# A change to a kernel

A Trainium2 kernel in raw Bass. Each change is traced through the code before it is run; then its result is given, and at the end why.

## The inputs

From the reference program:

~~~python
kernel_name = 'mk_seq_postln_d2_jaxref_r4_ad9d0a'
~~~

The reference program's inputs, by name, type and shape:

~~~text
L0_attn_x: float32 [2, 2048, 256]
L0_attn_ln1_g: float32 [256]
L0_attn_ln1_b: float32 [256]
L0_attn_in_proj_w: float32 [256, 1024]
L0_attn_conv_w: float32 [512, 1, 4]
L0_attn_conv_b: float32 [512]
L0_attn_x_proj_w: float32 [512, 32]
L0_attn_dt_proj_w: float32 [16, 512]
L0_attn_dt_proj_b: float32 [512]
L0_attn_A_log: float32 [512, 16]
L0_attn_D_skip: float32 [512]
L0_attn_out_proj_w: float32 [512, 256]
L0_attn_ln2_g: float32 [256]
L0_attn_ln2_b: float32 [256]
L0_attn_q_w: float32 [256, 256]
L0_attn_k_w: float32 [256, 64]
L0_attn_v_w: float32 [256, 64]
L0_attn_o_w: float32 [256, 256]
L0_attn_ln3_g: float32 [256]
L0_attn_ln3_b: float32 [256]
L0_attn_w1: float32 [256, 1024]
L0_attn_w2: float32 [1024, 256]
L0_attn_w3: float32 [256, 1024]
L0_ffn_centroids: float32 [8, 256]
L0_ffn_ln_g: float32 [256]
L0_ffn_ln_b: float32 [256]
L0_ffn_w1: float32 [8, 256, 1024]
L0_ffn_b1: float32 [8, 1024]
L0_ffn_w2: float32 [8, 1024, 256]
L0_ffn_b2: float32 [8, 256]
L1_attn_alpha: float32 []
L1_attn_Wq: float32 [256, 256]
L1_attn_bq: float32 [256]
L1_attn_Wk: float32 [256, 256]
L1_attn_bk: float32 [256]
L1_attn_Wv: float32 [256, 256]
L1_attn_bv: float32 [256]
L1_attn_W_o: float32 [16, 16, 16]
L1_attn_Wfc: float32 [256, 256]
L1_attn_bfc: float32 [256]
L1_ffn_w1: float32 [256, 1024]
L1_ffn_b1: float32 [1024]
L1_ffn_w2: float32 [1024, 256]
L1_ffn_b2: float32 [256]
~~~

## The kernel

This version passes the check below. Parts that the changes do not touch are left out, as marked.

~~~python
import math
from contextlib import ExitStack
import numpy as np
import concourse.bass as bass
from concourse import mybir
F32 = mybir.dt.float32
BF16 = mybir.dt.bfloat16
I32 = mybir.dt.int32
U32 = mybir.dt.uint32
ALU = mybir.AluOpType
ACT = mybir.ActivationFunctionType
AX = mybir.AxisListType
P = 128
B, L, D = 2, 2048, 256
# ... lines 15 to 18 left out
CH = 512
TPC = CH // P
NC = T // CH
EPS = 1e-5
DI, DS, DC = 512, 16, 4
ND = DI // P
H, DH = 16, 16
KV = 4
PAIRS = ((0, 0), (0, 1), (0, 2), (1, 0), (1, 1), (2, 0))
KS = len(PAIRS) * DH
KM = KS + 3
# ... lines 30 to 37 left out
        self.eng, self.sem, self.n = eng, sem, 0
# ... lines 39 to 49 left out
class Core:
    def __init__(self, nc, ctx, args, out):
        self.nc, self.ctx, self.a, self.out = nc, ctx, args, out
        sb = self.sb(ctx)
        self.X = sb("X", [P, NT, D], F32)
        self.WA = sb("WA", [P, WA_COLS], F32)
        self.WB = sb("WB", [P, WB_COLS], F32)
        self.ident = sb("ident", [P, P], F32)
        self.identb = sb("identb", [P, P], BF16)
# ... lines 59 to 62 left out
        self.slots = sb("slots", [P, NT], U32)
# ... lines 64 to 71 left out
    def sb(self, ctx):
        return lambda name, shape, dt: ctx.enter_context(self.nc.sbuf_tensor(name, shape, dt))
    def sem(self, name):
        self.stage_sems.append(
            self.nc.alloc_semaphore(name, num=self.first_sem + len(self.stage_sems)))
        return self.stage_sems[-1]
# ... lines 78 to 83 left out
        end = self.first_sem + len(self.stage_sems)
# ... lines 85 to 90 left out
def each_tile(eng, body, n=NT):
# ... lines 92 to 94 left out
def row_stats(dve, k, tile, rows=None):
# ... lines 96 to 98 left out
def variances(dve, k, chain, var_ready, first=0, n=NT):
# ... lines 100 to 110 left out
def inverse_roots(dve, k, chain, std_ready, turn, first=0, n=NT):
# ... lines 112 to 119 left out
def normalised(dve, k, out, tile, rows=None):
    rows = k.X[:, tile, :] if rows is None else rows
    one = tiles_of(tile, 1)
# ... lines 123 to 129 left out
MB = ND // HALF
CYCLE = HALF * DS
SLOTS = NC * CYCLE
RING, BRING = 4, 4
# ... lines 134 to 136 left out
        for kind, q, n in (("conv", c + 1, ND), ("out", c - 1, TPC // 2), ("bc", c + 1, 1),
                           ("turn", c + 2, KD), ("dt", c + 1, ND), ("xs", c + 2, ND),
                           ("gp", c + 2, ND)):
# ... lines 140 to 143 left out
    return sum(1 for i in range(g + 1) if i // CYCLE % (NC // B) != NC // B - 1)
# ... lines 145 to 147 left out
        sb = k.sb(ctx)
# ... lines 149 to 153 left out
        hh = k.WB[:, 0:4096].rearrange("p (u m n) -> p u m n", u=RING, m=MB)
# ... lines 155 to 190 left out
        def bank(kind, q, m=0):
            return PS[:, 5 + use[kind, q, m] % 3, :]
        def full(eng, kind, q, m=0):
            eng.wait_ge(w_full, use[kind, q, m] + 1)
        def freed(kind, q, m=0):
# ... lines 196 to 590 left out
NHP = H // 2
QB = 4
NJ = TPB // QB
NS = 2 * B
NQ = NS * NJ * 2
QRING, ORING = 4, 3
# ... lines 597 to 619 left out
RUNS = ((0, 3, 0), (48, 2, 1), (80, 1, 2))
# ... lines 621 to 624 left out
        rate, lead, build_lead, step = (4.2, 5, 5, 0.5) if causal else (2.0, 6, 6, 0.7)
        told, multiplied, projected, gap = (3, 6, 7, 0.7) if causal else (4.5, 8.5, 10, 0.9)
        span, apart = (12, (6, 18)) if causal else (9, (5, 10))
        self.windows, self.first = [], []
# ... lines 629 to 632 left out
        acts = []
# ... lines 634 to 637 left out
        at, when, ended, began, reached = float("inf"), [], {}, {}, {}
        for q, hh, w in reversed(maxima):
# ... lines 640 to 648 left out
        uses = []
# ... lines 650 to 658 left out
        need = []
# ... lines 660 to 663 left out
        end = float("inf")
        parts = ("q0", "r0", "q1", "r1", "k", "v") if causal else ("q0", "q1", "k0", "k1", "v0", "v1")
# ... lines 666 to 674 left out
        for kind, way in (("rows", 1), ("out", 1), (None, -1)):
# ... lines 676 to 686 left out
        self.use, self.item, self.source, ready = {}, {}, [], {}
# ... lines 688 to 713 left out
def stage_attention(k, causal):
    nc, a, X, PS = k.nc, k.a, k.X, k.PS
    nk = KV // 2 if causal else NHP
    tag = "g" if causal else "w"
    plan = Plan(causal)
    order, wins, first, use = plan.order, plan.windows, plan.first, plan.use
    per = 1 if causal else 2
    KRING = 2 * NJ if causal else NJ
    slots = 3 if causal else 4
# ... lines 723 to 725 left out
    with ExitStack() as ctx:
        sb = k.sb(ctx)
        QT = k.WB[0:KM, :].bitcast(BF16).rearrange("p (u h n) -> p u h n", u=QRING, h=NHP)
        o_w = k.WA[:, 0:4 * D].rearrange("p (g n) -> p g n", g=4)
        at = 4 * D
# ... lines 731 to 777 left out
        KT = sb(tag + "_KT", [KM, KRING, nk, CH], BF16)
        hT = sb(tag + "_hT", [P, 2, KD, CH], F32)
        raw = sb(tag + "_raw", [P, slots, CH], F32)
        parts = sb(tag + "_parts", [P, slots, 3, CH], BF16)
# ... lines 782 to 784 left out
        negm = sb(tag + "_negm", [P, 2, QB * 4], F32)
        mparts = sb(tag + "_mparts", [P, 2, 3, QB * 4], BF16)
        rowst = sb(tag + "_rowst", [3 * QB * 4, 2, P], BF16)
        d16 = sb(tag + "_d16", [P, ORING, QB * 4], F32)
        r16 = sb(tag + "_r16", [P, ORING, QB * 4], F32)
        def dram(name, shape, dt):
            return nc.dram_tensor(tag + name, shape, dt, kind="Internal").ap()
# ... lines 792 to 799 left out
        dm = dram("_dm", (2, 3 * QB * 4, P), BF16)
# ... lines 801 to 810 left out
        stored = [k.sem(f"{tag}_stored{i}") for i in range(slots)]
        built = [k.sem(f"{tag}_built{i}") for i in range(QRING)]
        rows_st, rows_in, den_st, den_in, inv_st, inv_in = (
            [k.sem(f"{tag}_{n}{i}") for i in range(2)]
            for n in ("rows_st", "rows_in", "den_st", "den_in", "inv_st", "inv_in"))
        N_BUILD = 2 * (len(PAIRS) if causal else len(RUNS)) + 1
# ... lines 817 to 820 left out
        def chunk(q):
            s, J, g = block_of(q)
            return NJ * s + J
        def region(s, c):
            return (NJ * s + c) % KRING
        def full(eng, *key):
            eng.wait_ge(w_full, use[key] + 1)
        def item(*key):
            return plan.item[key]
        def place(it, j):
            return 2 - j if not causal and plan.source[it][0][0] == "k" else j
        def item_rows(it):
            return 64 if causal and plan.source[it][0] == "k" else P
# ... lines 834 to 840 left out
        with nc.Block() as block:
            @block.sync
            def _(sp):
# ... lines 844 to 872 left out
                ones = a["c_ones"].rearrange("(one r) n -> one r n", one=1)
# ... lines 874 to 897 left out
                for what, *x in order:
                    if what == "store":
                        it, kind, b, c = x
                        sp.wait_ge(cast2, it + 1)
                        half = int(kind[1]) if len(kind) > 1 else 0
                        dst, n = (dk, min(P, 2 * nk * DH)) if kind[0] == "k" else (dq, P)
                        if causal:
                            dst = dst[b, :, n * half:n * half + n, CH * c:CH * c + CH]\
                                .rearrange("a p t -> p a t")
                        else:
                            dst = dst[b, half, c].rearrange("a d h t -> (d h) a t")
# ... lines 909 to 920 left out
                    elif what == "build":
                        u, = x
                        s, c = u // NJ, u % NJ
                        b, half = s // 2, s % 2
# ... lines 925 to 1002 left out
            def _(pool):
                if causal:
                    pool.memset(o_w, 0.0).then_inc(zeroed, 1)
                    pool.wait_ge(w_in, 16 * N_IN)
                    for j in range(2):
                        to, of = (slice(DH // 2 * i, DH // 2 * i + DH // 2) for i in (j, 1 - j))
# ... lines 1009 to 1032 left out
                for what, *x in order:
# ... lines 1034 to 1050 left out
                    elif what == "sum" and causal:
# ... lines 1052 to 1054 left out
                        now = raw[0:n, it % slots, :]
                        pool.tensor_tensor(now, now, turned_by[0:n, it % slots, :], ALU.add)\
                            .then_inc(summed, 1)
                    elif what == "rest":
# ... lines 1059 to 1061 left out
                        now = raw[0:n, it % slots, :]
# ... lines 1063 to 1071 left out
                    elif what == "parts":
                        q, = x
                        m, r = negm[:, 0, :], negm[:, 1, :]
                        to = mparts[:, q % 2, :, :]
# ... lines 1076 to 1189 left out
            def band_edge(dve, chain):
                dve.sem_inc(edge_asked, 1)
                dve.wait_ge(edge_told, 1)
                one = sig[:, 2:3]
# ... lines 1194 to 1214 left out
            def _(dve):
# ... lines 1216 to 1243 left out
                for what, *x in order:
# ... lines 1245 to 1295 left out
                    elif what == "use" and causal and x[0] in ("q0", "r0", "q1", "r1"):
# ... lines 1297 to 1302 left out
                        to = turned_by if rot else raw
# ... lines 1304 to 1336 left out
            def _(pe):
# ... lines 1338 to 1378 left out
                for what, *x in order:
# ... lines 1380 to 1439 left out
                    elif what == "use":
# ... lines 1441 to 1458 left out
                        elif kind in ("t0", "t1"):
                            _, b, c = x
                            kd = int(kind[1])
                            for j in range(QB):
                                t = TPB * b + QB * c + j
                                if causal:
                                    pe.wait_ge(hn_ready, QB * (NJ * b + c) + j + 1)
# ... lines 1466 to 1471 left out
                        else:
# ... lines 1473 to 1475 left out
                            for i, t in enumerate(tiles):
                                for kd in range(KD):
                                    mm = pe.matmul(PS[:, 7, n * i:n * i + n],
                                                   hT[:, x[2] % 2, kd, P * t:P * t + P],
                                                   v_w[:, kd, :],
                                                   start=(i == 0 and kd == 0),
# ... lines 1482 to 1492 stand in the diff
        for q in range(NQ):
            self.first.append(len(self.windows))
            self.windows += [(q, w) for w in turned[block_of(q)[1]]]
        self.first.append(len(self.windows))
        acts = []
# ... lines 1498 to 1500 left out
        at, when, ended, began = float("inf"), [], {}, {}
# ... lines 1502 to 1509 left out
        for m, ((q, w), n) in enumerate(zip(maxima, when)):
            early, late = (0.6, 0.65) if m and when[m - 1] == n else (-0.01, 0.24)
            acts += [(n + early, "max", 2 * m, q, 2, w), (n + late, "max", 2 * m + 1, q, 0, w)]
            self.last_max[q] = 2 * m + 1
# ... lines 1514 to 1520 stand in the diff
                     (closed + told + 0.1, "inv_out", q),
                     (closed + (told + multiplied) / 2 - 0.2, "inv_in", q),
                     (closed + multiplied, "mul", q)]
        need = []
        for u in range(NS * NJ):
            need.append(began[2 * u])
            acts.append((need[u] - build_lead, "build", u))
        end = float("inf")
# ... lines 1529 to 1535 stand in the diff
                uses.append((begin + i * span / 8, kind, b, c))
        taken, placed = [], []
        for kind, way in (("rows", 1), ("out", 1), (None, -1)):
            chosen = [x for x in uses if x[1] == kind or kind is None and
# ... lines 1540 to 1549 left out
        self.use, self.item, self.source, ready = {}, {}, [], {}
        for i, (at, *key) in enumerate(sorted(placed)):
# ... lines 1552 to 1556 left out
            if kind == "rows":
                acts.append((at + 2 * step, "rows_in", *key[1:]))
            if kind == "t0":
                acts.append((at - 4 * step, "hn", *key[1:]))
            if kind in ("r0", "r1", "k"):
# ... lines 1562 to 1569 stand in the diff
            assert ready[u // (2 * NJ), u % NJ] < p - build_lead
        self.order = [a[1:] for a in sorted(acts, key=lambda a: a[0])]
# ... lines 1572 to 1579 left out
def stage_causal_attention(k):
    nc, a, X, PS = k.nc, k.a, k.X, k.PS
# ... lines 1582 to 1593 stand in the diff
        at += KD * D
        r_w = k.WA[:, at:at + KD * D].rearrange("p (c n) -> p c n", c=KD)
        at += KD * D
        k_w = k.WA[:, at:at + KD * P].rearrange("p (c n) -> p c n", c=KD)
# ... lines 1598 to 1605 stand in the diff
        negmean = sb("g_negmean", [P, NT], F32)
        hn = sb("g_hn", [P, QB, D], F32)
        turned_by = sb("g_tb", [P, slots, CH], F32)
# ... lines 1609 to 1651 stand in the diff
            return PS[:, MAX_BANKS[i % 3], :]
        def full(eng, *key):
            eng.wait_ge(w_full, use[key] + 1)
        def emptied(eng, *key):
            i = ring[key]
            eng.wait_ge(bank_free[i % 3], i // 3 + 1)
        def item(*key):
            return plan.item[key]
        def item_rows(it):
# ... lines 1661 to 1667 stand in the diff
            return slice(t, t + 2)
        with nc.Block() as block:
            @block.sync
            def _(sp):
                def load(dst, src, **kw):
                    sp.dma_start(dst, src, **kw).then_inc(w_in, 16)
# ... lines 1674 to 1680 left out
                weight(q_w, "q_w")
                weight(k_w[:, :, 0:64], "k_w")
# ... lines 1683 to 1688 stand in the diff
                    load(o_w[rows_of(h, DH), :, :], wo[h])
                sp.wait_ge(rope_out, NJ)
                sp.dma_start(dc, pT[0:2 * DH, 0, :, :].rearrange("p c n -> p (c n)"))\
                    .then_inc(rope_st, 16)
                sp.wait_ge(rope_st, 16)
                for i in range(2):
# ... lines 1695 to 1707 stand in the diff
                        emptied(sp, "v", b, c)
                        sp.dma_start(dv[b, c], Vst[:, :, :, :]).then_inc(v_stored, 16)
                    elif what == "build":
# ... lines 1711 to 1746 stand in the diff
                        if q >= 2:
                            sp.wait_ge(normed, q - 1)
# ... lines 1749 to 1756 left out
                    elif what == "inv_out":
                        q, = x
                        sp.wait_ge(inv_done, q + 1)
                        sp.dma_start(dn[q % 4, 1].rearrange("h (i e) -> (h i) e", e=QB * 4),
                                     r16[:, q % ORING, :]).then_inc(inv_st[q % 2], 16)
                    elif what == "inv_in":
                        q, = x
                        sp.wait_ge(inv_st[q % 2], 16 * (q // 2 + 1))
                        for h in range(4):
                            sp.dma_start(rden[rows_of(h, 32), q % ORING, :],
                                         dn[q % 4, 1, h].unsqueeze(0).broadcast_to([32, CH]))\
                                .then_inc(inv_in[q % 2], 16)
            N_IN = n_in[0]
# ... lines 1770 to 1776 stand in the diff
                    for kd in range(KD):
                        q_in, q_out = (w[:, kd, :].rearrange("p (h d) -> p h d", d=DH)
# ... lines 1779 to 1782 left out
                        pool.tensor_copy(k_out[:, :, to], k_in[:, :, of]).then_inc(swapped, 1)
                pool.wait_ge(norm_ready, 1)
                for what, *x in order:
                    if what == "hn":
# ... lines 1787 to 1790 left out
                        for j in range(QB):
                            t = TPB * b + QB * c + j
                            pool.tensor_scalar(hn[:, j, :], X[:, t, :], negmean[:, t:t + 1],
                                               k.rstd[:, t:t + 1], ALU.add, ALU.mult)\
                                .then_inc(hn_ready, 1)
                    elif what == "sum":
                        it, = x
                        n = item_rows(it)
                        emptied(pool, *plan.source[it])
# ... lines 1800 to 1805 stand in the diff
                        if q >= ORING:
                            full(pool, "out", q - ORING, 1)
                        pool.tensor_tensor(On[:, q % ORING, :], Ot[:, q % ORING, :],
                                           rden[:, q % ORING, :], ALU.mult).then_inc(normed, 1)
            @block.scalar
            def _(act):
                finish_norm_act(act, k, var_ready, std_ready)
                for c in range(NJ):
                    act.wait_ge(rope_mm, c + 1)
                    act.activation(pT[0:2 * DH, 0, c, :], PS[0:2 * DH, c, :], ACT.Copy)\
                        .then_inc(rope_out, 1)
                act.wait_ge(rope_st, 16)
                act.wait_ge(w_in, 16 * N_IN)
                act.wait_ge(v_set, 2)
                act.preload_act_table(ACT.Exp)
                for what, *x in order:
                    if what == "turn":
                        n, pair = x
                        q, (j, at, width, _, _) = wins[n]
                        act.wait_ge(st, 2 * n + pair + 1)
                        if pair == 0 and n >= 2:
                            act.wait_ge(pv, n - 1)
                        act.activation(pT[:, n % 2, 2 * pair:2 * pair + 2, 0:width],
                                       PS[:, 2 * pair:2 * pair + 2, at:at + width],
                                       ACT.Exp, scale=DH ** -0.5).then_inc(ex, 1)
                    elif what == "pv":
                        n, = x
                        q = wins[n][0]
                        if n + 1 == first[q + 1]:
                            act.wait_ge(pv, n + 1)
                            if q >= ORING:
# ... lines 1837 to 1849 stand in the diff
                        act.activation(hT[:, side, kd, :], bank(i), ACT.Identity,
                                       scale=gb[:, 0, kd:kd + 1], bias=gb[:, 1, kd:kd + 1])\
                            .then_inc(bank_free[i % 3], 1)
                    elif what == "use" and x[0] == "v":
# ... lines 1854 to 1856 left out
                        if b or c:
                            act.wait_ge(v_stored, 16 * (NJ * b + c))
                        act.activation(Vst[:, :, :, 0:DH],
                                       bank(i)[:, 0:QB * 64].rearrange("p (t h d) -> p t h d",
                                                                       t=QB, d=DH), ACT.Copy)\
                            .then_inc(bank_free[i % 3], 1)
            @block.vector
            def _(dve):
# ... lines 1865 to 1868 left out
                dve.sem_inc(norm_ready, 1)
# ... lines 1870 to 1874 left out
                dve.wait_ge(cs_in, 16 * 2 * NHP)
                for what, *x in order:
                    if what == "max":
                        m, q, hh, (i, k0, width, m0, m_width, m_at) = x
                        for e in range(2):
                            r = ring["max", m] + e
                            dve.wait_ge(mx, 2 * m + e + 1)
                            scores = bank(r)[:, 0:width]
                            to = mxp[:, q % 6, i % QB, hh + e, k0 // CH:k0 // CH + 1]
# ... lines 1884 to 1890 left out
                            ins.then_inc(bank_free[r % 3], 1)
                    elif what == "parts":
                        q, = x
                        J = block_of(q)[1]
# ... lines 1895 to 1904 stand in the diff
                        q, = x
                        dve.wait_ge(den_in[q % 2], 16 * (q // 2 + 1))
                        dve.reciprocal(r16[:, q % ORING, :], d16[:, q % ORING, :])\
                            .then_inc(inv_done, 1)
                    elif what == "use" and x[0] == "out":
# ... lines 1910 to 1912 left out
                        dve.tensor_tensor(X[:, tiles, :], X[:, tiles, :],
                                          bank(i).rearrange("p (t d) -> p t d", t=2), ALU.add)\
                            .then_inc(bank_free[i % 3], 1)
# ... lines 1916 to 1922 left out
                    elif what == "use" and x[0] in ("q0", "r0", "q1", "r1"):
# ... lines 1924 to 1929 left out
                        to = turned_by if rot else raw
                        dve.tensor_tensor(to[:, it % slots, :], bank(i),
                                          cs[:, rot, CH * c:CH * c + CH], ALU.mult)\
                            .then_inc(bank_free[i % 3], 1)
                    elif what == "use" and x[0] == "k":
# ... lines 1935 to 1942 left out
                        ins.then_inc(bank_free[i % 3], 1)
            @block.tensor
            def _(pe):
                pe.wait_ge(w_in, 16 * N_IN)
                for c in range(NJ):
                    for i in range(QB):
                        t = QB * c + i
                        mm = pe.transpose(PS[0:2 * DH, c, P * i:P * i + P],
                                          rope[:, t, :, :].rearrange("p a d -> p (a d)"),
                                          k.ident[:, :])
# ... lines 1953 to 1958 stand in the diff
                def project(dst, w, lo, n, side):
                    for kd in range(KD):
                        mm = pe.matmul(dst, w[:, kd, lo:lo + n], hT[:, side, kd, :], start=(kd == 0),
                                       stop=(kd == KD - 1))
                    return mm
                for what, *x in order:
                    if what == "max":
                        m, q, hh, (i, k0, width, *_) = x
# ... lines 1967 to 1995 stand in the diff
                                mm = pe.matmul(PS[:, hh, at:at + m_width], k.identb[:, :],
                                               mask_k[:, m_at:m_at + m_width],
                                               start=False, stop=True)
                        mm.then_inc(st, 1)
                    elif what == "pv":
# ... lines 2001 to 2004 left out
                        pe.wait_ge(ex, 2 * n + 2)
                        if opens and q:
                            pe.wait_ge(o_out, q)
# ... lines 2008 to 2012 left out
                        mm.then_inc(pv, 1)
                    elif what == "use":
                        kind, i = x[0], ring[tuple(x)]
# ... lines 2016 to 2024 stand in the diff
                            pe.wait_ge(normed, q + 1)
                            for t in range(2):
# ... lines 2027 to 2031 left out
                        elif kind in ("t0", "t1"):
                            _, b, c = x
                            kd = int(kind[1])
                            for j in range(QB):
                                pe.wait_ge(hn_ready, QB * (NJ * b + c) + j + 1)
# ... lines 2037 to 2056 left out
def stage_mlp(k, kind):
# ... lines 2058 to 2060 left out
    with ExitStack() as ctx:
        sb = k.sb(ctx)
# ... lines 2063 to 2091 left out
        w_e, rows_in = ([k.sem(f"{tag}_{n}{u}") for u in range(2)] for n in ("w_e", "rows"))
        stored = k.pool_dma_sem(tag + "_stored") if expert else k.sem(tag + "_stored")
# ... lines 2094 to 2099 left out
        with nc.Block() as block:
# ... lines 2101 to 2318 left out
            def _(pe):
# ... lines 2320 to 2329 left out
                def transpose(c, it, u):
                    if expert:
                        pe.wait_ge(rows_in[u], 16 * it + 16)
                    elif swiglu:
                        pe.wait_ge(hn_ready, TPC * c + TPC)
                    for kd in range(KD):
                        for j in range(TPC):
                            src = X[:, TPC * c + j, :] if gelu else hn[:, u, j, :]
                            mm = pe.transpose(PS[:, 4 + kd, P * j:P * j + P],
                                              src[:, P * kd:P * kd + P], k.ident[:, :])
                        mm.then_inc(hnT, 1)
                def body(c, it, u, first, last):
# ... lines 2342 to 2358 left out
                    for j in range(TPC):
                        pe.wait_ge(x_out, TPC * c + j + 7)
                        dst = PS[:, 6 + j % 2, 0:D]
# ... lines 2362 to 2382 left out
class ExpertPlan:
    def __init__(self):
        step, pick = 2.6, 1.7
# ... lines 2386 to 2389 left out
        acts, at = [], 0.0
# ... lines 2391 to 2416 left out
        self.after = self.order[asks[-1] + 1:]
def stage_route(k):
    nc, a, X, PS = k.nc, k.a, k.X, k.PS
    plan = ExpertPlan()
    with ExitStack() as ctx:
        sb = k.sb(ctx)
# ... lines 2423 to 2443 left out
        before = sb("r_before", [P, P], F32)
        onesb = sb("r_onesb", [P, P], BF16)
        onesf = sb("r_onesf", [P, P], F32)
        ones = sb("r_ones", [P, NT], F32)
        left = sb("r_left", [P, NT], F32)
        key = sb("r_key", [P, NT], F32)
# ... lines 2450 to 2456 left out
        one = sb("r_one", [P, 8], F32)
# ... lines 2458 to 2468 left out
        need, found, n_hit, total = (one[:, i:i + 1] for i in range(4))
# ... lines 2470 to 2482 left out
        with nc.Block() as block:
# ... lines 2484 to 2603 left out
            def _(dve):
# ... lines 2605 to 2628 left out
                raw = score[:, :, :].bitcast(U32)
# ... lines 2630 to 2877 left out
        core = Core(nc, ctx, args, out)
# ... lines 2879 to 2926 left out
~~~

## The check

Each version is built for the chip and then run in the instruction-level simulator with its race detector on. The run must end, and the outputs must be finite and agree with the reference within bounds. A version can fail by a data race, a semaphore race, a deadlock, NaN or inf, wrong values, a read of memory that it has not written, or a refusal by the build. The simulator fills memory that was never written with NaN and refuses most reads of bytes that still belong to an earlier tile.

## Change 1, to the kernel above

~~~diff
--- before.py
+++ after.py
@@ -1482,11 +1482,16 @@
                                                    stop=(kd == KD - 1), skip_group_check=True)
                         mm.then_inc(w_full, 1)
 MAX_BANKS = (4, 5, 7)
-KQ = DH + 1
+QSLOTS, KREGIONS = 3, 6
+HALVES = ((0, 16, 32, 48, 64, 80), (64, 80, 96, 112, 0, 16))
+MAIN = (slice(0, 64), slice(64, P))
+SHIFT = (96, 32)
+USED = (99, P)
+SPLIT = ((0, 0), (0, 1), (1, 0), (1, 1), (2, 0), (0, 2))
 class CausalPlan:
     def __init__(self):
         scores, turned = causal_windows()
-        lead, build_lead, step, rate = 5, 6, 0.6, 1.06
+        lead, build_lead, step, rate = 5.5, 6, 0.6, 1.06
         told, multiplied, projected, gap = 4.5, 9, 10.5, 0.7
         span, apart = 12, (6, 18)
         self.windows, self.first = [], []
@@ -1514,7 +1519,7 @@
         uses = []
         for q in range(NQ):
             closed = self.first[q + 1] + 0.45
-            uses.append((ended[q] + 1.0, "rows", q))
+            uses.append((ended[q] + 1.0 + step, "rows", q))
             uses += [(closed + projected + 1.2 * gap * r, "out", q, r) for r in range(2)]
             acts += [(ended[q] + 0.1, "parts", q), (closed + 0.2, "den", q),
                      (closed + told / 2, "den_in", q), (closed + told, "inv", q),
@@ -1529,7 +1534,7 @@
         prepared = []
         for b in reversed(range(B)):
             for c in reversed(range(NJ)):
-                end = min(need[2 * NJ * b + c] - build_lead - 5 * step - 1, end - apart[b])
+                end = min(need[2 * NJ * b + c] - build_lead - 6 * step - 1, end - apart[b])
                 prepared.append((b, c, end - span))
         for b, c, begin in reversed(prepared):
             for i, kind in enumerate(("t0", "t1", "q0", "r0", "q1", "r1", "k", "v")):
@@ -1562,8 +1567,10 @@
                 it = len(self.item)
                 self.item[("q" + kind[1] if kind[0] == "r" else kind, *key[1:])] = it
                 self.source.append(tuple(key))
-                acts += [(at + step, "sum", it), (at + step * 3, "store", it, *key)]
-                ready[key[1], key[2]] = at + step * 3
+                acts += [(at + step * (j + 1), name, it) for j, name in enumerate(
+                    ("sum", "part0", "rest", "part1", "part2"))]
+                acts.append((at + step * 6, "store", it, *key))
+                ready[key[1], key[2]] = at + step * 6
             if kind == "v":
                 acts.append((at + 2 * step, "store_v", *key[1:]))
         for u, p in enumerate(need):
@@ -1582,12 +1589,14 @@
     nk = KV // 2
     plan = CausalPlan()
     order, wins, first, use, ring = plan.order, plan.windows, plan.first, plan.use, plan.ring
-    KRING = 2 * NJ
     slots = 3
     pre = "L0_attn_"
     with ExitStack() as ctx:
         sb = k.sb(ctx)
-        KT = k.WB[:, :].rearrange("p (u g n) -> p u g n", u=KRING, g=nk)
+        QT = k.WB[:, 0:QSLOTS * NHP * CH // 2].bitcast(BF16).rearrange(
+            "p (u h n) -> p u h n", u=QSLOTS, h=NHP)
+        raw = k.WB[:, QSLOTS * NHP * CH // 2:QSLOTS * NHP * CH // 2 + slots * CH].rearrange(
+            "p (u n) -> p u n", u=slots)
         o_w = k.WA[:, 0:4 * D].rearrange("p (g n) -> p g n", g=4)
         at = 4 * D
         q_w = k.WA[:, at:at + KD * D].rearrange("p (c n) -> p c n", c=KD)
@@ -1598,8 +1607,8 @@
         at += KD * P
         v_w = k.WA[:, at:at + KD * 64].rearrange("p (c n) -> p c n", c=KD)
         at += KD * 64
-        V = k.WA[:, at:at + KRING * QB * nk * 32].rearrange(
-            "p (u t h d) -> p u t h d", u=KRING, t=QB, h=nk)
+        V = k.WA[:, at:at + KREGIONS * QB * nk * 32].rearrange(
+            "p (u t h d) -> p u t h d", u=KREGIONS, t=QB, h=nk)
         cs = sb("g_cs", [P, 2, L], F32)
         rope = sb("g_rope", [P, TPB, 2, DH], F32)
         gb = sb("g_gb", [P, 2, KD], F32)
@@ -1609,43 +1618,46 @@
         mask_q = sb("g_mq", [P, CH], BF16)
         mask_k = sb("g_mk", [P, P], BF16)
         Vst = sb("g_Vst", [P, QB, 2 * nk, 32], F32)
-        QT = sb("g_QT", [P, QRING, nk, CH], F32)
+        KT = sb("g_KT", [P, KREGIONS, nk, 2, CH], BF16)
         hT = sb("g_hT", [P, 2, KD, CH], F32)
-        raw = sb("g_raw", [P, slots, CH], F32)
+        parts = sb("g_parts", [P, slots, 3, CH], BF16)
         pT = sb("g_pT", [P, 2, 4, CH], F32)
         Ot, rden, On = (sb("g" + n, [P, ORING, CH], F32) for n in ("_Ot", "_rden", "_On"))
         mxp = sb("g_mxp", [P, 6, QB, 4, NJ], F32)
         negm = sb("g_negm", [P, 2, QB * 4], F32)
-        rowst = sb("g_rowst", [QB * 4, 2, P], F32)
+        mparts = sb("g_mparts", [P, 2, 3, QB * 4], BF16)
+        rowst = sb("g_rowst", [3 * QB * 4, 2, P], BF16)
         d16 = sb("g_d16", [P, ORING, QB * 4], F32)
         r16 = sb("g_r16", [P, ORING, QB * 4], F32)
-        def dram(name, shape):
-            return nc.dram_tensor("g" + name, shape, F32, kind="Internal").ap()
-        dq = dram("_dq", (B, 2, NJ, P, CH))
-        dk = dram("_dk", (B, NJ, KV * DH, CH))
+        def dram(name, shape, dt=F32):
+            return nc.dram_tensor("g" + name, shape, dt, kind="Internal").ap()
+        dq = dram("_dq", (B, 2, NJ, 3, P, CH), BF16)
+        dk = dram("_dk", (B, NJ, 3, KV * DH, CH), BF16)
         dv = dram("_dv", (B, NJ, P, QB, 2 * nk, 32))
         dn = dram("_dn", (4, 2, 4, CH))
-        dm = dram("_dm", (2, QB * 4, P))
+        dm = dram("_dm", (2, 3 * QB * 4, P), BF16)
         dc = dram("_dc", (2 * DH, L))
-        (w_in, zeroed, swapped, norm_ready, rope_mm, rope_out, rope_st, cs_in, ones_set, v_set,
-         hn_ready, w_full, summed, v_stored, mx, m_red, st, ex, pv, o_out, inv_done, normed,
+        (w_in, zeroed, swapped, norm_ready, rope_mm, rope_out, rope_st, cs_in, ones_in, v_set,
+         blank, hn_ready, w_full, summed, cast0, rest1, cast1, cast2, v_stored, mx, m_red, m_step,
+         m_parts, st, ex, pv, o_out, inv_done, normed,
          x_out, var_ready, std_ready) = k.sems(
-            "g", "w_in zeroed swapped norm_ready rope_mm rope_out rope_st cs_in ones_set v_set "
-            "hn_ready w_full summed v_stored mx m_red st ex pv o_out inv_done normed "
+            "g", "w_in zeroed swapped norm_ready rope_mm rope_out rope_st cs_in ones_in v_set "
+            "blank hn_ready w_full summed cast0 rest1 cast1 cast2 v_stored mx m_red m_step "
+            "m_parts st ex pv o_out inv_done normed "
             "x_out var std")
         bank_free = [k.sem(f"g_bank_free{i}") for i in range(3)]
         stored = [k.sem(f"g_stored{i}") for i in range(slots)]
-        built = [k.sem(f"g_built{i}") for i in range(QRING)]
+        built = [k.sem(f"g_built{i}") for i in range(QSLOTS)]
         rows_st, rows_in, den_st, den_in, inv_st, inv_in = (
             [k.sem(f"g_{n}{i}") for i in range(2)]
             for n in ("rows_st", "rows_in", "den_st", "den_in", "inv_st", "inv_in"))
-        N_BUILD = 4 + 4 + 1
+        N_BUILD = 4 * len(SPLIT) + 1
         n_in = [0]
         def chunk(q):
             s, J, g = block_of(q)
             return NJ * s + J
         def region(s, c):
-            return (NJ * s + c) % KRING
+            return (NJ * s + c) % KREGIONS
         def rows_of(hh, n):
             return slice(32 * hh, 32 * hh + n)
         def bank(i):
@@ -1661,7 +1673,16 @@
             return 64 if plan.source[it][0] == "k" else P
         def claim_raw(eng, it):
             if it >= slots:
-                eng.wait_ge(stored[it % slots], 16 * (it // slots))
+                eng.wait_ge(cast2, it - slots + 1)
+        def wait_build(eng, u):
+            s, c = u // NJ, u % NJ
+            for kind in (f"q{s % 2}", "k"):
+                it = item(kind, s // 2, c)
+                eng.wait_ge(stored[it % slots], 16 * (it // slots + 1))
+            if u >= QSLOTS:
+                eng.wait_ge(pv, first[2 * (u - QSLOTS) + 2])
+            if u >= KREGIONS:
+                eng.wait_ge(pv, first[2 * NJ * ((u - KREGIONS) // NJ + 1)])
         def out_tiles(q, r):
             s, J, g = block_of(q)
             t = TPB * (s // 2) + QB * J + 2 * r
@@ -1683,6 +1704,13 @@
                 weight(v_w, "v_w")
                 load(mask_q[:, CH - P:CH], a["c_mask_q"])
                 load(mask_k[:, :], a["c_mask_k"])
+                ones = a["c_ones"].rearrange("(one r) n -> one r n", one=1)
+                sp.wait_ge(blank, 2)
+                for e in range(2):
+                    for u in range(KREGIONS):
+                        sp.dma_start(KT[SHIFT[e]:SHIFT[e] + 3, u, :, e, :],
+                                     ones[:, :, 0:nk * CH].rearrange("o r (g n) -> (o r) g n", g=nk)
+                                     .broadcast_to([3, nk, CH])).then_inc(ones_in, 16)
                 sp.wait_ge(zeroed, 1)
                 wo = a[pre + "o_w"].rearrange("(g h d) n -> h d g n", h=4, d=DH)
                 for h in range(4):
@@ -1695,13 +1723,13 @@
                     for h in range(NHP):
                         sp.dma_start(cs[DH * h:DH * h + DH, i, :], dc[DH * i:DH * i + DH, :])\
                             .then_inc(cs_in, 16)
-                sp.wait_ge(ones_set, 1)
                 for what, *x in order:
                     if what == "store":
                         it, kind, b, c = x
-                        sp.wait_ge(summed, it + 1)
+                        sp.wait_ge(cast2, it + 1)
                         dst = dk[b, c] if kind[0] == "k" else dq[b, int(kind[1]), c]
-                        sp.dma_start(dst, raw[0:item_rows(it), it % slots, :])\
+                        sp.dma_start(dst.rearrange("a p t -> p a t"),
+                                     parts[0:item_rows(it), it % slots, :, :])\
                             .then_inc(stored[it % slots], 16)
                     elif what == "store_v":
                         b, c = x
@@ -1711,36 +1739,38 @@
                         u, = x
                         s, c = u // NJ, u % NJ
                         b, half = s // 2, s % 2
-                        for kind in (f"q{half}", "k"):
-                            it = item(kind, b, c)
-                            sp.wait_ge(stored[it % slots], 16 * (it // slots + 1))
+                        wait_build(sp, u)
                         sp.wait_ge(v_stored, 16 * (NJ * b + c + 1))
-                        if u >= QRING:
-                            sp.wait_ge(pv, first[2 * (u - QRING) + 2])
-                        q_src = dq[b, half, c].rearrange("(g h d) t -> h d g t", h=4, d=DH)
-                        k_src = dk[b, c, nk * DH * half:nk * DH * half + nk * DH, :]\
-                            .rearrange("(g d) t -> d g t", d=DH)
-                        for h in range(4):
-                            sp.dma_start(QT[rows_of(h, DH), u % QRING, :, :], q_src[h])\
-                                .then_inc(built[u % QRING], 16)
-                            sp.dma_start(KT[rows_of(h, DH), region(s, c), :, :], k_src)\
-                                .then_inc(built[u % QRING], 16)
+                        for e in range(2):
+                            for row, (qp, kp) in zip(HALVES[e], SPLIT):
+                                rows = slice(row, row + DH)
+                                sp.dma_start(QT[rows, u % QSLOTS, e:NHP:2, :],
+                                             dq[b, half, c, qp].rearrange(
+                                                 "(h e d) t -> e d h t", e=2, d=DH)[e])\
+                                    .then_inc(built[u % QSLOTS], 16)
+                                n = nk * DH
+                                sp.dma_start(KT[rows, region(s, c), :, e, :],
+                                             dk[b, c, kp, n * half:n * half + n]
+                                             .rearrange("(g d) t -> d g t", d=DH))\
+                                    .then_inc(built[u % QSLOTS], 16)
                         sp.dma_start(V[:, region(s, c), :, :, :],
                                      dv[b, c, :, :, nk * half:nk * half + nk, :])\
-                            .then_inc(built[u % QRING], 16)
+                            .then_inc(built[u % QSLOTS], 16)
                     elif what == "use" and x[0] == "rows":
                         q = x[1]
                         emptied(sp, "rows", q)
                         if q >= 2:
-                            sp.wait_ge(rows_in[q % 2], 16 * (q // 2))
+                            sp.wait_ge(rows_in[q % 2], 32 * (q // 2))
                         sp.dma_start(dm[q % 2], rowst[:, q % 2, :]).then_inc(rows_st[q % 2], 16)
                     elif what == "rows_in":
                         q, = x
                         s, J, g = block_of(q)
                         sp.wait_ge(rows_st[q % 2], 16 * (q // 2 + 1))
-                        sp.dma_start(QT[DH:P:32, chunk(q) % QRING, g, :],
-                                     dm[q % 2].rearrange("(h i) t -> h (i t)", h=4))\
-                            .then_inc(rows_in[q % 2], 16)
+                        rows = dm[q % 2].rearrange("(a h e i) t -> e a h (i t)", a=3, h=2, e=2)
+                        for e in range(2):
+                            sp.dma_start(QT[SHIFT[e]:SHIFT[e] + 3, chunk(q) % QSLOTS,
+                                            4 * g + e:4 * g + 4:2, :], rows[e])\
+                                .then_inc(rows_in[q % 2], 16)
                     elif what == "den":
                         q, = x
                         sp.wait_ge(o_out, q + 1)
@@ -1770,7 +1800,8 @@
             @block.gpsimd
             def _(pool):
                 pool.memset(o_w, 0.0).then_inc(zeroed, 1)
-                pool.memset(KT, 1.0).then_inc(ones_set, 1)
+                pool.memset(KT[32:64, :, :, 1, :], 0.0).then_inc(blank, 1)
+                pool.memset(QT[32:64, :, 1:NHP:2, :], 0.0).then_inc(blank, 1)
                 pool.wait_ge(w_in, 16 * N_IN)
                 for j in range(2):
                     to, of = (slice(DH // 2 * i, DH // 2 * i + DH // 2) for i in (j, 1 - j))
@@ -1800,6 +1831,35 @@
                         now = raw[0:n, it % slots, :]
                         pool.tensor_tensor(now, now, turned_by[0:n, it % slots, :], ALU.add)\
                             .then_inc(summed, 1)
+                    elif what == "rest":
+                        it, = x
+                        n = item_rows(it)
+                        pool.wait_ge(cast0, it + 1)
+                        now = raw[0:n, it % slots, :]
+                        pool.tensor_tensor(now, now, parts[0:n, it % slots, 0, :], ALU.subtract)\
+                            .then_inc(rest1, 1)
+                    elif what == "part2":
+                        it, = x
+                        n = item_rows(it)
+                        pool.wait_ge(cast1, it + 1)
+                        pool.tensor_tensor(parts[0:n, it % slots, 2, :], raw[0:n, it % slots, :],
+                                           parts[0:n, it % slots, 1, :], ALU.subtract)\
+                            .then_inc(cast2, 1)
+                    elif what == "parts":
+                        q, = x
+                        m, r = negm[:, 0, :], negm[:, 1, :]
+                        to = mparts[:, q % 2, :, :]
+                        pool.wait_ge(m_red, q + 1)
+                        if q >= 2:
+                            full(pool, "rows", q - 2)
+                        pool.tensor_copy(to[:, 0, :], m).then_inc(m_step, 1)
+                        pool.wait_ge(m_step, 3 * q + 1)
+                        pool.tensor_tensor(r, m, to[:, 0, :], ALU.subtract).then_inc(m_step, 1)
+                        pool.wait_ge(m_step, 3 * q + 2)
+                        pool.tensor_copy(to[:, 1, :], r).then_inc(m_step, 1)
+                        pool.wait_ge(m_step, 3 * q + 3)
+                        pool.tensor_tensor(to[:, 2, :], r, to[:, 1, :], ALU.subtract)\
+                            .then_inc(m_parts, 1)
                     elif what == "mul":
                         q, = x
                         pool.wait_ge(inv_in[q % 2], 64 * (q // 2 + 1))
@@ -1837,13 +1897,27 @@
                                 act.wait_ge(normed, q - ORING + 1)
                             act.activation(Ot[:, q % ORING, :], PS[:, 6, :], ACT.Copy)\
                                 .then_inc(o_out, 1)
+                    elif what == "part0":
+                        it, = x
+                        n = item_rows(it)
+                        act.wait_ge(summed, it + 1)
+                        if it >= slots:
+                            act.wait_ge(stored[it % slots], 16 * (it // slots))
+                        act.activation(parts[0:n, it % slots, 0, :], raw[0:n, it % slots, :],
+                                       ACT.Copy).then_inc(cast0, 1)
+                    elif what == "part1":
+                        it, = x
+                        n = item_rows(it)
+                        act.wait_ge(rest1, it + 1)
+                        act.activation(parts[0:n, it % slots, 1, :], raw[0:n, it % slots, :],
+                                       ACT.Copy).then_inc(cast1, 1)
                     elif what == "use" and x[0] == "rows":
                         q, i = x[1], ring[tuple(x)]
                         full(act, "rows", q)
                         if q >= 2:
                             act.wait_ge(rows_st[q % 2], 16 * (q // 2))
-                        act.activation(rowst[:, q % 2, :], bank(i)[0:QB * 4, 0:P], ACT.Copy)\
-                            .then_inc(bank_free[i % 3], 1)
+                        act.activation(rowst[:, q % 2, :], bank(i)[0:3 * QB * 4, 0:P // 2].bitcast(BF16),
+                                       ACT.Copy).then_inc(bank_free[i % 3], 1)
                     elif what == "use" and x[0] in ("t0", "t1"):
                         kd, side, i = int(x[0][1]), x[2] % 2, ring[tuple(x)]
                         full(act, *x)
@@ -1895,10 +1969,10 @@
                         end = ring["max", plan.last_max[q]] + 2
                         for r in range(end - 3, end):
                             dve.wait_ge(bank_free[r % 3], r // 3 + 1)
-                        if q >= 2:
-                            full(dve, "rows", q - 2)
+                        if q:
+                            dve.wait_ge(m_parts, q)
                         dve.tensor_reduce(
-                            negm[:, q % 2, :].rearrange("p (h i) -> p h i", h=4),
+                            negm[:, 0, :].rearrange("p (h i) -> p h i", h=4),
                             mxp[:, q % 6, :, :, 0:J + 1].rearrange("p i h c -> p h i c"),
                             AX.X, ALU.max, negate=True).then_inc(m_red, 1)
                     elif what == "inv":
@@ -1953,6 +2027,7 @@
                     mm.then_inc(rope_mm, 1)
                 pe.wait_ge(swapped, 2 * KD)
                 pe.wait_ge(rope_out, NJ)
+                pe.wait_ge(ones_in, 32 * KREGIONS)
                 def claim(i):
                     if i >= 3:
                         pe.wait_ge(bank_free[i % 3], i // 3)
@@ -1967,29 +2042,30 @@
                         s, J, g = block_of(q)
                         u = chunk(q)
                         if plan.last_max.get(q - 1, -1) + 1 == m:
-                            pe.wait_ge(built[u % QRING], 16 * N_BUILD * (u // QRING + 1))
+                            pe.wait_ge(built[u % QSLOTS], 16 * N_BUILD * (u // QSLOTS + 1))
                         for e in range(2):
                             claim(ring["max", m] + e)
                         for e in range(2):
-                            rows = rows_of(hh + e, DH)
                             pe.matmul(bank(ring["max", m] + e)[:, 0:width],
-                                      QT[rows, u % QRING, g, P * (i % QB):P * (i % QB) + P],
-                                      KT[rows, region(s, k0 // CH), g, 0:width],
+                                      QT[MAIN[e], u % QSLOTS, 4 * g + hh + e,
+                                         P * (i % QB):P * (i % QB) + P],
+                                      KT[MAIN[e], region(s, k0 // CH), g, e, 0:width],
                                       start=True, stop=True).then_inc(mx, 1)
                     elif what == "turn":
                         n, pair = x
                         q, (j, at, width, m_width, m_at) = wins[n]
                         s, J, g = block_of(q)
                         if n == first[q] and pair == 0:
-                            pe.wait_ge(rows_in[q % 2], 16 * (q // 2 + 1))
+                            pe.wait_ge(rows_in[q % 2], 32 * (q // 2 + 1))
                         if n:
                             pe.wait_ge(ex, 2 * n + pair - 1)
                         for hh in (2 * pair, 2 * pair + 1):
-                            rows = rows_of(hh, KQ)
+                            n_rows = USED[hh % 2]
                             mm = pe.matmul(PS[:, hh, at:at + width],
-                                           KT[rows, region(s, j // QB), g,
+                                           KT[0:n_rows, region(s, j // QB), g, hh % 2,
                                               P * (j % QB):P * (j % QB) + P],
-                                           QT[rows, chunk(q) % QRING, g, at:at + width],
+                                           QT[0:n_rows, chunk(q) % QSLOTS, 4 * g + hh,
+                                              at:at + width],
                                            start=True, stop=not m_width)
                         if m_width:
                             for hh in (2 * pair, 2 * pair + 1):
@@ -2016,9 +2092,10 @@
                         claim(i)
                         if kind == "rows":
                             q = x[1]
-                            pe.wait_ge(m_red, q + 1)
-                            mm = pe.transpose(bank(i)[0:QB * 4, 0:P], negm[:, q % 2, :],
-                                              k.ident[:, :])
+                            pe.wait_ge(m_parts, q + 1)
+                            mm = pe.transpose(bank(i)[0:3 * QB * 4, 0:P // 2].bitcast(BF16),
+                                              mparts[:, q % 2, :, :].rearrange("p a n -> p (a n)"),
+                                              k.identb[:, :])
                         elif kind == "out":
                             _, q, r = x
                             s, J, g = block_of(q)
~~~

### Trace

1. The hunks, in order.
- Constants: `QSLOTS, KREGIONS = 3, 6`, `HALVES`, `MAIN`, `SHIFT`, `USED`, `SPLIT`; `lead` 5.5.
- Plan: "rows" later, preparation earlier; actions "part0", "rest", "part1", "part2" before "store".
- `QT` (bf16) and `raw` become views of `WB`; `V` has 6 regions; `KT`, `parts`, `mparts`, `rowst`, `dq`, `dk`, `dm` are bf16.
- Semaphores `ones_in`, `blank`, `cast0`, `rest1`, `cast1`, `cast2`, `m_step`, `m_parts`; `N_BUILD` = 25; `region` modulo 6.
- `claim_raw` on `cast2`; new `wait_build`.
- Sync: loads of `ones` into `KT`; `ones_set` wait removed; "store" from `parts`; 25 build DMAs; two "rows_in" DMAs.
- Pool: two memsets; "rest", "part2", "parts".
- Act: "part0", "part1", bf16 read of the bank.
- Dve: reduce into `negm[:, 0, :]`, wait on `m_parts`.
- Pe: `ones_in` wait, new operands in "max" and "turn", bf16 transpose.

2. Numbers. L = 2048 gives TPB = 16, NJ = 4; NS = 4, NQ = 32, NHP = 8, nk = 2. There are 16 builds u = 4s + c. `QT` takes 3·8·512/2 = 6144 fp32 columns, `raw` 1536 more, 7680 in all. The old `KT` view split `WB` into 8·2 pieces whose windows are CH wide, 8192 columns. It fits.

3. SBUF per partition. Added: `KT` 6·2·2·512·2 = 24576, `parts` 3·3·512·2 = 9216, `mparts` 192. Removed: `QT` 16384, `raw` 6144. Growth is about 11.5 KB. Some of the other allocations are left out, so the total cannot be formed.

4. Which rows of `QT` and `KT` are written? For e = 0, `HALVES[0]` covers rows 0..95 and `SHIFT[0]` rows 96..98; "turn" reads `0:99`. All written. For e = 1, `HALVES[1]` covers 64..127 and 0..31, `SHIFT[1]` rows 32..34, and the memsets zero 32..63; "turn" reads 0:128. "max" reads `MAIN[0]` = 0:64 and `MAIN[1]` = 64:128, the first four pairs of `SPLIT`, written by the build. The shift rows of `QT` with e = 1 come after the memset: `sp.wait_ge(blank, 2)` precedes every later DMA from sync. Both operands and partitions start at 0 or 64, which is a legal tile position.

5. Head order. Build: row of `dq` = 32h + 16e + d goes to slot `e:NHP:2` index h, so slot 2h + e holds head 2h + e. The reader uses `4 * g + hh + e`. `dm` rows are 16a + 4·hh + i, read as `(a h e i)` with hh = 2h + e, and land in slots `4 * g + e:4 * g + 4:2`. Consistent.

6. The load of ones. `ones` is `a["c_ones"].rearrange("(one r) n -> one r n", one=1)`, shape [1, r, n]. After `"o r (g n) -> (o r) g n"` it is [r, 2, 512], then `.broadcast_to([3, nk, CH])`. This needs r = 1 or r = 3 and n ≥ 1024, and a bf16 source, because the Trainium skill page "DMA: Bandwidth & Descriptors" allows a cast only on GpSimd-issued DMAs. The declaration of `c_ones` is left out. The count: 2·6 DMAs · 16 = 192 = `32 * KREGIONS`.

7. DMA counts. Build: 2·6·2 + 1 = 25 = `4 * len(SPLIT) + 1`. `rows_in`: two DMAs per q, 32·(q//2+1) at pe; q = 0 gives 32, q = 31 gives 512. Could q + 2 feed the same semaphore before q is complete? The sync "rows" use waits `rows_in[q % 2], 32 * (q // 2)` before its store, and "rows_in" follows that store through `rows_st`. `built[u % 3]`: build u waits `pv` past the windows of chunk u − 3, which follow pe's wait on `built`.

8. The split chain for item it. `summed` → act "part0" → `cast0` → pool "rest" → `rest1` → act "part1" → `cast1` → pool "part2" → `cast2` → "store". "part2" reads `raw` written by "rest" on the same engine; `cast1` follows `rest1`, which orders it. `parts` slot reuse: it = 3 waits `stored[0]` ≥ 16, the store of item 0. `raw` reuse: it = 3 waits `cast2` ≥ 1, the last read of item 0. `turned_by` is read in "sum", upstream of `cast2`. Each semaphore has one incrementing engine.

9. Can the reuse waits precede their producers in program order? Items are made at "r0", "r1", "k", nominally at begin + 4.5, 7.5, 9 (spacing 12/8 = 1.5). "part2" is at +3.0, "store" at +3.6. The next chunk begins at least 6 later by `apart`; for b = 0 the spacing can be 6 or whatever `need` allows. With spacing 6, the next q0 writes `raw` at begin + 9, while "part2" of the item three back, made at "r0", is nominally at begin + 7.5: item indices follow sorted time, so the interleaving matters. The placement lines 1540 to 1549 and lines 1924 to 1929 and 1935 to 1942 are left out; this cannot be settled from the printed lines.

10. The maxima. Dve for q waits `m_parts` ≥ q, so pool has finished reading `negm[:, 0, :]` of q − 1. Pool for q = 0 waits `m_step` 1, 2, 3; for q = 31, 94, 95, 96. Its write of `r` at q follows `m_red` ≥ q + 1, which follows `m_parts` ≥ q, the last read of `r`. `mparts[:, q % 2]` is rewritten after `full(pool, "rows", q - 2)`. The bf16 transpose writes [48, 128] with an even count from a word boundary, which the page "PSUM — Partial Sum Buffer" gives as landing correctly. Act reads the same 48 × 128.

11. Region reuse of `KT` and `V`. `u >= KREGIONS` waits `pv ≥ first[8·((u−6)//4+1)]`. u = 6 overwrites region 0 (s = 0) and waits `first[8]`; u = 7 region 1, `first[8]`; u = 8 overwrites chunk 2, `first[8]`; u = 10 overwrites chunk 4 (s = 1), `first[16]`; u = 15 overwrites chunk 9 (s = 2), `first[24]`. The data order is right. The `QSLOTS` wait for u = 6 is `first[8]` as well.

12. Can those waits block? For u = 8 the `QSLOTS` wait is `first[12]`; for u = 10, `first[16]` both. So the region wait never exceeds the slot wait: u = 14 gives `first[24]` and `first[24]`. The slot wait tightened from u − 4 to u − 3. Sync blocks at build u until chunk u − 3 has finished "pv"; that needs "rows_in" of q ≤ 2u − 4, issued from sync. Build u is placed at `began[2u] − 6`. At an s boundary chunks are short: if q of J has about 4(J+1) windows or fewer, chunks 4 and 5 take 8 and 16 windows. Build 6 then sits near the start of q = 12's maxima minus 6, after chunk 3's windows begin. "rows_in" of q = 8 precedes q = 8's first window, with which chunk 4 starts, while build 6 is about 24 windows after chunk 4 starts, less its lead. The order holds with margin on these estimates; `causal_windows` is left out.

13. "max" on pe. Two matmuls on row tiles 0 and 64 write `bank(r)` and `bank(r + 1)`, different banks. In "turn" every matmul starts at row 0. The `mx` and `claim` counts are unchanged.

14. Values. Six bf16 pairs drop only terms near 2^-24. The maximum uses four pairs and is slightly off, which cancels in the normalisation. Zero rows 35..63 multiply zero.

15. Weighing. No printed line gives a certain fault. Open are the shape and dtype of `c_ones`, the space total and the plan's order. The riskiest new access is the build's overwrite of `KT` and `V` regions, closed by `eng.wait_ge(pv, first[2 * NJ * ((u - KREGIONS) // NJ + 1)])`. The version is expected to pass.

Verdict before the run: it passes the check (chance of passing: 62 in 100).

### Result

The version failed with a data race.

~~~text
RaceCondition: Serialization hazard (Pool instruction with Q7 core 2 writing SBUF partitions 32-47 then Pool instruction with Q7 core 0 writing SBUF partitions 32-47): the earlier instruction is Pool instruction #332 and engine Pool is only synchronized with Pool instructions through #331 when the current instruction issues; two Q7 cores both reading, or both writing, the same 16 SBUF partitions at the same time can corrupt data and hang the Pool engine (seen on trn2 hardware). Make the Pool engine wait for the earlier instruction's completion before it issues the current one.
Earlier instruction:
I-9398 :  PL Memset out=[dt.float32@WA_set:[[6144, 128], [1, 1024]]] mode=Const constant=0  update:S[g_zeroed]++1
Current instruction:
I-9399 :  PL Memset out=[dt.bfloat16@g_KT_set+393728:[[12288, 32], [1024, 12], [1, 512]]] mode=Const constant=0  update:S[g_blank]++1
~~~

## Trying a fix

The message names two adjacent Pool memsets. The earlier, #332, clears `o_w`, 128 partitions from 0, so Q7 core 2 writes partitions 32-47. The current one clears `KT[32:64, :, :, 1, :]`. Cores are counted from the operand's start partition, here 32, so core 0 writes 32-47. Pool is synchronized only through #331: no wait stands between the two, and different addresses in those partitions do not help. Change 1 set this off by replacing `pool.memset(KT, 1.0)`, which also began at 0. The repair must make Pool wait for `zeroed` before the `KT` memset. The `QT[32:64]` memset has the same start, so it needs no other wait. Before the copies, which likely start at 0, `w_in` at its full count covers `load(o_w[...])`, issued after sync's `sp.wait_ge(blank, 2)`.

~~~diff
--- before.py
+++ after.py
@@ -1801,4 +1801,5 @@
             def _(pool):
                 pool.memset(o_w, 0.0).then_inc(zeroed, 1)
+                pool.wait_ge(zeroed, 1)
                 pool.memset(KT[32:64, :, :, 1, :], 0.0).then_inc(blank, 1)
                 pool.memset(QT[32:64, :, 1:NHP:2, :], 0.0).then_inc(blank, 1)
~~~

`zeroed` is raised once, by the completion of the `o_w` memset, so the wait for 1 orders both partition-32 memsets after it. It cannot block, because its producer stands directly before it on Pool, and sync's own wait on `zeroed` is unchanged. No count or buffer grows. What remains is a fault that the early stop may have hidden: the left-out plan placement against the tighter slot waits, or the left-out waits in the swap copies. Chance of passing: 77 in 100.

The patched version passed the check.

The run confirms that the wait on `zeroed` removes the reported race and that no second fault showed in the simulator; the patched version was not run on a chip. The patch cures the fault. It gives up the overlap of the `KT` memset with the `o_w` memset and no part of the change. No wait on `blank` was added on Pool, and the check passed with the order that `w_in` gives; no other place to mend shows.

## Why change 1 failed

Two Q7 cores may not both write, or both read, the same 16 partitions at once, whichever tensors they touch. The message states this rule, and the Trainium skill's "GPSIMD Engine Reference" adds that consecutive Pool instructions are no barrier between cores. Before the change both memsets covered all 128 partitions from 0, so each core kept its own. The message reports corruption and hangs seen on trn2, so a chip would be at risk.

The trace in hindsight. No step looked at the Pool neighbours of the two new memsets. Step 4 used them only as writers: "the memsets zero 32..63", closed by "`sp.wait_ge(blank, 2)` precedes every later DMA from sync". That orders Pool against sync, not Pool against Pool. The diff prints `pool.memset(o_w, 0.0)` directly above `pool.memset(KT[32:64, ...])`, which was enough to find the pair. Step 15's "No printed line gives a certain fault" was false for that reason, and it named the region overwrite as the riskiest access instead.

Step 4's quoted claim itself holds: the `ones` loads into `KT` and the later writes of `QT` all come after that wait. Step 3 missed that `rowst` shrinks from 1024 to 512 bytes per partition, so the growth is 10944 bytes and not about 11.5 KB; nothing rests on it. Step 14's "Zero rows 35..63 multiply zero" holds. The open points of steps 6, 9 and 12 were no faults: the patched version keeps those lines unchanged and passes.

To carry over. When a change adds a GpSimd compute instruction or moves its start partition, compare its operands with those of the Pool instructions before and after it. Where two operands are both read or both written, start at different partitions and overlap in partitions so that two cores share 16 of them, check for a wait that orders the later instruction after the earlier one's completion, even when the tensors differ.
